# A change to a kernel

A Trainium2 kernel in raw Bass. Each change is traced through the code before it is run; then its result is given, and at the end why.

## The inputs

The reference program's inputs, by name, type and shape:

~~~text
x: float32 [16, 64, 256]
ctx_768: float32 [16, 1024, 192]
L0_xattn_Wq: float32 [256, 256]
L0_xattn_bq: float32 [256]
L0_xattn_Wk: float32 [256, 192]
L0_xattn_bk: float32 [256]
L0_xattn_Wv: float32 [256, 192]
L0_xattn_bv: float32 [256]
L0_attn_w_qkv: float32 [256, 768]
L0_attn_ln_w: float32 [256]
L0_attn_w_proj: float32 [256, 256]
L0_ffn_gate_w: float32 [8, 256]
L0_ffn_w1: float32 [8, 256, 704]
L0_ffn_w2: float32 [8, 704, 256]
L0_ffn_w3: float32 [8, 256, 704]
L0_ffn_sw1: float32 [256, 384]
L0_ffn_sw2: float32 [384, 256]
L0_ffn_sw3: float32 [256, 384]
L1_xattn_Wq: float32 [256, 256]
L1_xattn_bq: float32 [256]
L1_xattn_Wkv: float32 [512, 192]
L1_xattn_bkv: float32 [512]
L1_xattn_Wo: float32 [256, 256]
L1_xattn_bo: float32 [256]
L1_attn_attention_mask: int32 [4, 512]
L1_attn_ln_attn_g: float32 [256]
L1_attn_ln_attn_b: float32 [256]
L1_attn_Wq: float32 [256, 256]
L1_attn_bq: float32 [256]
L1_attn_Wk: float32 [256, 256]
L1_attn_bk: float32 [256]
L1_attn_Wv: float32 [256, 256]
L1_attn_bv: float32 [256]
L1_attn_ln_conv_g: float32 [256]
L1_attn_ln_conv_b: float32 [256]
L1_attn_conv_w: float32 [256, 64, 4]
L1_attn_conv_b: float32 [256]
L1_attn_ln_boom_g: float32 [256]
L1_attn_ln_boom_b: float32 [256]
L1_attn_Wb: float32 [1024, 256]
L1_attn_bb: float32 [1024]
L1_attn_Wu: float32 [256, 1024]
L1_attn_bu: float32 [256]
L1_ffn_router_W: float32 [256, 8]
L1_ffn_router_b: float32 [8]
L1_ffn_W1: float32 [8, 256, 1024]
L1_ffn_b1: float32 [8, 1024]
L1_ffn_W2: float32 [8, 1024, 256]
L1_ffn_b2: float32 [8, 256]
L2_xattn_Wq: float32 [256, 512]
L2_xattn_Wk: float32 [192, 512]
L2_xattn_Wv: float32 [192, 512]
L2_xattn_Wo: float32 [512, 256]
L2_xattn_bo: float32 [256]
L2_attn_theta_log: float32 [128]
L2_attn_nu_log: float32 [128]
L2_attn_gamma_log: float32 [128]
L2_attn_B_re: float32 [128, 256]
L2_attn_B_im: float32 [128, 256]
L2_attn_C_re: float32 [256, 128]
L2_attn_C_im: float32 [256, 128]
L2_attn_D: float32 [256]
L2_ffn_Wg: float32 [256, 8]
L2_ffn_bg: float32 [8]
L2_ffn_W1: float32 [8, 256, 1024]
L2_ffn_W2: float32 [8, 256, 1024]
L2_ffn_W3: float32 [8, 1024, 256]
L3_xattn_Wq: float32 [256, 512]
L3_xattn_Wk: float32 [192, 512]
L3_xattn_Wv: float32 [192, 512]
L3_xattn_Wo: float32 [512, 256]
L3_xattn_bo: float32 [256]
L3_attn_in_proj_w: float32 [256, 1024]
L3_attn_conv_w: float32 [512, 1, 3]
L3_attn_conv_b: float32 [512]
L3_attn_x_proj_w: float32 [512, 544]
L3_attn_dt_proj_w: float32 [512, 512]
L3_attn_dt_proj_b: float32 [512]
L3_attn_out_proj_w: float32 [512, 256]
L3_attn_A_log: float32 [512, 16]
L3_attn_D_param: float32 [512]
L3_ffn_k0: bool [512, 1024]
L3_ffn_k1: bool [1024, 1024]
L3_ffn_k2: bool [1024, 256]
L3_ffn_s0: float32 []
L3_ffn_s1: float32 []
L3_ffn_s2: float32 []
~~~

## The kernel

This version passes the check below. Parts that the changes do not touch are left out, as marked.

~~~python
import concourse.bass as bass
from concourse import mybir
from contextlib import ExitStack
F32 = mybir.dt.float32
BF16 = mybir.dt.bfloat16
U8 = mybir.dt.uint8
I32 = mybir.dt.int32
ALU = mybir.AluOpType
ACT = mybir.ActivationFunctionType
AX = mybir.AxisListType
P = 128
B, S, D = 16, 64, 256
T = B * S
NT = T // P
DC = D // P
SK, CC = 1024, 192
C1 = CC - P
KT = SK // P
HALF = 512
# ... lines 20 to 35 left out
        self.chip, self.nc = chip, chip.nc
# ... lines 37 to 46 left out
    def sbuf(self, *shape, dtype=F32):
        self.chip.names = n = self.chip.names + 1
        return self.stack.enter_context(self.nc.sbuf_tensor(f"buf{n}", list(shape), dtype))
    def psum(self, *shape):
        self.chip.names = n = self.chip.names + 1
        return self.stack.enter_context(self.nc.psum_tensor(f"acc{n}", list(shape), F32))
    def sems(self, n):
        return [self.mine.pop() for _ in range(n)]
# ... lines 55 to 63 left out
def begin(chip, X, xn, xnT, ident, loads, sets=()):
    layer_norm(chip, X, xnT, ident, keep=xn, sets=sets, loads=loads)
class Chain:
    def __init__(self, eng, sem, base=0):
        self.eng, self.sem, self.base, self.n = eng, sem, base, 0
    def link(self, ins):
        self.n += 1
        ins.then_inc(self.sem, 1)
        self.eng.wait_ge(self.sem, self.base + self.n)
def layer_norm(chip, src, dstT, ident, eps=1e-5, keep=None, gain=None, sets=(), loads=()):
# ... lines 74 to 80 left out
        turned = [[st.psum(P, HALF) for h in range(2)] for c in range(DC)]
# ... lines 82 to 154 left out
def matmul_jobs(chip, jobs, loads, setup=None, nbanks=6, then=None):
# ... lines 156 to 161 left out
        turn, counts = [], {"act": 0, "dve": 0}
        for _, _, on, _ in jobs:
# ... lines 164 to 222 left out
def is_scalar_engine(eng):
    return eng.engine == mybir.EngineType.Activation
def halves(h):
    return slice(h * HALF, (h + 1) * HALF)
# ... lines 227 to 230 left out
        def sb(*shape):
            chip.names = n = chip.names + 1
            return es.enter_context(nc.sbuf_tensor(f"lru{n}", list(shape), F32))
# ... lines 234 to 290 left out
        jobs = []
        for dst, wt in ((re[0], Bre), (im[0], Bim)):
# ... lines 293 to 321 left out
        jobs = []
# ... lines 323 to 348 left out
        turned, written = st.sems(2)
# ... lines 350 to 368 left out
    def sb(*shape, dtype=F32):
        chip.names = n = chip.names + 1
        return es.enter_context(chip.nc.sbuf_tensor(f"buf{n}", list(shape), dtype))
    return sb
def tile(j):
    return slice(j * P, (j + 1) * P)
def binary_mlp(chip, X, xn, xnT, ident, w):
    F = 1024
    FC = F // P
    with ExitStack() as es:
        sb = buffers(chip, es)
# ... lines 380 to 411 left out
        jobs = []
        for n, (wt, src, kc, dst) in enumerate(((W0, xnT, DC, h1), (W1, h1, FC, h2))):
# ... lines 414 to 425 left out
def conv_pool_mlp(chip, X, xn, xnT, ident, w):
    K, F = 4, 1024
    FC = F // P
    PAD = K - 1
    with ExitStack() as es:
        sb = buffers(chip, es)
# ... lines 432 to 434 left out
        Wb, Wu, W = sb(P, DC, F), sb(P, FC, D), sb(P, 3, DC, D)
# ... lines 436 to 461 left out
        layer_norm(chip, H, aT, ident, gain=(w["ln_attn_g"], w["ln_attn_b"]))
# ... lines 463 to 501 left out
        layer_norm(chip, H, aT, ident, gain=(w["ln_boom_g"], w["ln_boom_b"]))
        g = sb(P, FC, T)
        jobs = []
# ... lines 505 to 510 left out
        jobs = []
# ... lines 512 to 520 left out
def peeled(eng, n, first=1, last=0):
# ... lines 522 to 528 left out
def route(chip, X, xn, xnT, ident, gate, gate_bias, K, share, w, choice, chosen, loads):
    nc = chip.nc
    with ExitStack() as es:
        sb = buffers(chip, es)
# ... lines 533 to 538 left out
        jobs = []
# ... lines 540 to 547 left out
        with Stage(chip) as st:
# ... lines 549 to 558 left out
            def _(dve):
                c = Chain(dve, steps)
                L = logits[:, :, :]
# ... lines 562 to 586 left out
def routed_experts(chip, X, xn, xnT, ident, choice, chosen, K, tables, width, gated, loads_of, shared=None):
    nc = chip.nc
    bias = not gated
# ... lines 590 to 592 left out
    RING = 4
    with ExitStack() as es:
        sb = buffers(chip, es)
        pos, picked = sb(P, NT, E), sb(P, NT, E)
        before = sb(P, NT + 1, E)
# ... lines 598 to 601 left out
        row, scale = sb(P, K, NT), sb(P, K, NT)
# ... lines 603 to 609 left out
        jobs = [([(ones[:, :], before[:, NT, :])], (P, E), "dve", copy_out(count[:, :])),
                ([(tri[:, :], chosen[:, :, :].rearrange(flat)), (ones[:, :], before[:, 0:NT, :].rearrange(flat))],
                 (P, NT * E), "dve", copy_out(pos[:, :, :].rearrange(flat)))]
        matmul_jobs(chip, jobs, [], setup=prefixes)
# ... lines 614 to 878 left out
        sb = buffers(chip, es)
# ... lines 880 to 897 left out
        sb = buffers(chip, es)
# ... lines 899 to 909 left out
def capacity_experts(chip, X, xn, xnT, ident, w):
# ... lines 911 to 916 left out
    K = 2
    RING = 4
    with ExitStack() as es:
        sb = buffers(chip, es)
        choice, chosen, gate, gb = sb(P, NT, E), sb(P, NT, E), sb(P, DC, E), sb(1, E)
        slot, before, spill = sb(P, NT, E), sb(P, NT, E), sb(P, NT, E)
        tri, ones, firsts = sb(P, P), sb(P, P), sb(P, 3 * E)
        row, scale = sb(P, K, NT), sb(P, K, NT)
# ... lines 925 to 960 left out
        jobs = [([(tri[:, :], chosen[:, :, :].rearrange(flat)), (ones[:, :], before[:, :, :].rearrange(flat))],
                 (P, NT * E), "dve", copy_out(slot[:, :, :].rearrange(flat)))]
        matmul_jobs(chip, jobs, [], setup=prefixes, then={"dve": places})
# ... lines 964 to 1139 left out
def attend_context(chip, X, q0, q1, out0, out1, out_bias, ones, w, heads, ident):
    nc = chip.nc
    HT = min(heads, 2)
    R = HT * S
    N = heads // HT
# ... lines 1145 to 1148 left out
    K1 = q1.shape[0]
    NB = 2 if N > 1 else 4
    with Stage(chip) as st:
        ctx = [st.sbuf(P, KT, CC) for _ in range(NB)]
        ct0, ct1 = [st.sbuf(P, SK) for _ in range(NB)], [st.sbuf(K1, SK) for _ in range(NB)]
        a0, a1 = [st.sbuf(P, heads, S) for _ in range(NB)], [st.sbuf(K1, heads, S) for _ in range(NB)]
        probs = [st.sbuf(R, SK) for _ in range(2)]
        probsT = [st.sbuf(P, KT, R) for _ in range(2)]
        mixed = [st.sbuf(R, CC) for _ in range(2)]
        m0, m1 = st.sbuf(P, heads, P), st.sbuf(C1, heads, P)
        negmax, total, inverse = st.sbuf(R, 4), st.sbuf(R, 4), st.sbuf(R, 4)
        acc_s = [st.psum(R, SK) for _ in range(2)]
        acc_t = st.psum(P, KT, R)
        acc_o = st.psum(R, HALF)
        acc_my = st.psum(P, HALF)
        acc_m0, acc_m1, acc_y = acc_my[:, 0:R], acc_my[0:C1, R:2 * R], acc_my[:, D:2 * D]
        ctx_in = st.sems(NB)
# ... lines 1166 to 1258 left out
        def _(act):
            def body(i, u, g):
                if live(g, 0):
# ... lines 1262 to 1266 left out
                    act.activation(probs[u % 2][:, :], acc_s[u % 2][:, :], ACT.Exp, bias=negmax[:, u % 4:u % 4 + 1],
                                   accum_out=total[:, u % 4:u % 4 + 1]).then_inc(probs_ready, 1)
                if live(g, 3):
                    v = (u - 3) % U
                    h0, at = v % N * HT, (v // N) % 2 * S
# ... lines 1272 to 1280 left out
        def _(dve):
# ... lines 1282 to 1284 left out
            def body(i, u, g):
# ... lines 1286 to 1294 left out
                if live(g, 4) and (u - 4) % PAIR == PAIR - 1:
                    p = i * (U // PAIR) + (u - 3 - PAIR) // PAIR
                    at = bass.ds(p, 1)
# ... lines 1298 to 1311 left out
def one_head_xattn(chip, X, xn, xnT, ident, w):
    with ExitStack() as es:
        sb = buffers(chip, es)
        qT, q0, q1 = sb(P, DC, T), sb(P, 1, T), sb(C1 + 1, 1, T)
        Wq, Wk, bq = sb(P, DC, D), sb(P, DC, CC + 1), sb(P, DC)
        out0, out1, bv, ones = sb(P, 1, D), sb(C1, 1, D), sb(1, D), sb(1, P)
# ... lines 1318 to 1320 left out
        jobs = []
        for m in range(DC):
            for h in range(2):
                def write(eng, acc, m=m, h=h):
# ... lines 1325 to 1327 left out
        jobs = []
# ... lines 1329 to 1334 left out
def attend_eight(chip, X, q0, q1, out0, out1, bias, w, ident):
    nc = chip.nc
    HEADS = 8
    UNITS, PAIRS, ROUNDS = B * 4, B * 2, B // 2
    L = D
    with Stage(chip) as st:
        ctx = [st.sbuf(P, KT, CC) for _ in range(2)]
        ct0, ct1 = [st.sbuf(P, SK) for _ in range(2)], [st.sbuf(P, HALF) for _ in range(2)]
        probs = [st.sbuf(P, SK) for _ in range(2)]
        probsT = [st.sbuf(P, KT, 2 * P) for _ in range(2)]
        m0, m1 = [st.sbuf(P, HEADS, P) for _ in range(2)], [st.sbuf(P, HEADS // 2, P) for _ in range(2)]
        negmax, total, inverse = st.sbuf(P, 4), st.sbuf(P, 4), st.sbuf(P, 4)
        acc_s = [st.psum(P, SK) for _ in range(2)]
# ... lines 1348 to 1350 left out
        keys_in, ctx_in = st.sems(2), st.sems(2)
# ... lines 1352 to 1373 left out
        def _(pe):
            def score(u):
                b, r = u // 4, u % 4
                x, s = b % 2, acc_s[u % 2]
                if r == 0:
                    pe.wait_ge(keys_in[x], 48 * (b // 2) + 48)
                if u >= 2:
                    pe.wait_ge(exp_done, u - 1)
                for h in range(2):
                    pe.matmul(s[:, halves(h)], q0[:, b, 2 * r:2 * r + 2, :], ct0[x][:, halves(h)],
                              start=True, stop=False)
                for h in range(2):
                    at = slice(h * C1, h * C1 + C1)
                    ins = pe.matmul(s[:, halves(h)], q1[at, b, 2 * r:2 * r + 2, :], ct1[x][at, :],
                                    start=False, stop=True)
                ins.then_inc(scored, 1)
            def turn(u):
                pe.wait_ge(normed, u + 1)
                if u:
                    pe.wait_ge(turned_copied, u)
                for k in range(KT):
                    ins = pe.transpose(acc_t[:, k, :], probs[u % 2][:, tile(k)], ident[:, :])
                ins.then_inc(turned, 1)
            def mix(p):
                x, y = p // 2 % 2, p % 2
                if y == 0:
                    pe.wait_ge(ctx_in[x], 16 * (p // 4) + 16)
                pe.wait_ge(turned_copied, 2 * p + 2)
                if p:
                    pe.wait_ge(mixed_copied, p)
                for k in range(KT):
                    pe.matmul(acc_m[:, 0:2 * P], ctx[x][:, k, 0:P], probsT[y][:, k, :], start=(k == 0),
                              stop=(k == KT - 1))
                for k in range(KT):
                    for s in range(2):
                        ins = pe.matmul(acc_m[s * C1:s * C1 + C1, 2 * P:3 * P], ctx[x][:, k, P:CC],
                                        probsT[y][:, k, tile(s)], start=(k == 0),
                                        stop=(k == KT - 1))
                ins.then_inc(mixed, 1)
            def project(g):
                pe.wait_ge(mixed_copied, 4 * g + 4)
                if g:
                    pe.wait_ge(added, g)
                for h in range(HEADS):
                    pe.matmul(acc_y[:, 0:L], m0[g % 2][:, h, :], out0[:, h, :], start=(h == 0), stop=False)
                for h in range(HEADS // 2):
                    ins = pe.matmul(acc_y[:, 0:L], m1[g % 2][:, h, :], out1[:, h, :], start=False,
                                    stop=(h == HEADS // 2 - 1))
                ins.then_inc(y_filled, 1)
# ... lines 1423 to 1435 left out
        def _(act):
            def exponent(u):
                act.wait_ge(max_ready, u + 1)
                if u >= 2:
                    act.wait_ge(turned, u - 1)
                act.activation(probs[u % 2][:, :], acc_s[u % 2][:, :], ACT.Exp, bias=negmax[:, u % 4:u % 4 + 1],
                               accum_out=total[:, u % 4:u % 4 + 1]).then_inc(exp_done, 1)
            def keep(p):
                g, e, at = p // 4, p % 2, p // 2 % 2 * S
                act.wait_ge(mixed, p + 1)
                if g >= 2 and p % 4 == 0:
                    act.wait_ge(y_filled, g - 1)
                act.copy(m0[g % 2][:, 4 * e:4 * e + 4, at:at + S],
                         acc_m[:, 0:2 * P].rearrange("p (h s) -> p h s", s=S))
                act.copy(m1[g % 2][:, 2 * e:2 * e + 2, at:at + S],
                         acc_m[:, 2 * P:3 * P].rearrange("p (h s) -> p h s", s=S)).then_inc(mixed_copied, 1)
# ... lines 1452 to 1458 left out
        def _(dve):
            def largest(u):
                dve.wait_ge(scored, u + 1)
                dve.tensor_reduce(negmax[:, u % 4:u % 4 + 1], acc_s[u % 2][:, :], AX.X, ALU.max, negate=True
                                  ).then_inc(max_ready, 1)
            def normalise(u):
                v = slice(u % 4, u % 4 + 1)
                dve.wait_ge(exp_done, u + 1)
                dve.reciprocal(inverse[:, v], total[:, v]).then_inc(inverse_ready, 1)
                dve.wait_ge(inverse_ready, u + 1)
                dve.tensor_scalar(probs[u % 2][:, :], probs[u % 2][:, :], inverse[:, v], None, ALU.mult
                                  ).then_inc(normed, 1)
            def keep(u):
                p, x = u // 2, u % 2
                dve.wait_ge(turned, u + 1)
                if p >= 2:
                    dve.wait_ge(mixed, p - 1)
                dve.tensor_copy(probsT[p % 2][:, :, tile(x)], acc_t[:, :, :]).then_inc(turned_copied, 1)
            def add(g):
                if g == 0:
                    dve.wait_ge(biased, 1)
                dve.wait_ge(y_filled, g + 1)
                dve.tensor_tensor(X[:, g, :], X[:, g, :], acc_y[:, 0:L], ALU.add).then_inc(added, 1)
# ... lines 1482 to 1493 left out
def eight_head_xattn(chip, X, xn, xnT, ident, w):
    HEADS, DH = 8, 64
    INNER = HEADS * DH
    MC = INNER // P
    with ExitStack() as es:
        sb = buffers(chip, es)
        q0, q1 = sb(P, B, HEADS, S), sb(P, B, HEADS, S)
        out0, out1, bias = sb(P, HEADS, D), sb(P, HEADS // 2, D), sb(P, D)
        with ExitStack() as inner:
            ib = buffers(chip, inner)
            qT, Wq = ib(P, MC, T), ib(P, DC, INNER)
            WkT, WvT, Wo = ib(P, MC, 2 * P), ib(P, MC, CC), ib(P, MC, D)
# ... lines 1506 to 1509 left out
            for m in range(MC):
                for h in range(2):
                    def write(eng, acc, m=m, h=h):
# ... lines 1513 to 1520 left out
            for i in range(MC):
                for t, qd in enumerate((q0, q1)):
                    for h in range(2):
                        for e in range(2):
                            at = slice(e * DH, e * DH + DH)
                            def write(eng, acc, qd=qd, n=2 * i + e, h=h):
                                dst = qd[:, 8 * h:8 * h + 8, n, :]
                                src = acc.rearrange("p (b s) -> p b s", s=S)
                                return eng.copy(dst, src) if is_scalar_engine(eng) else eng.tensor_copy(dst, src)
                            jobs.append(([(WkT[at, i, tile(t)], qT[at, i, halves(h)])], (P, HALF),
                                         ("act", "dve")[e], write))
            for i in range(MC):
                for e in range(2):
                    at = slice(e * DH, e * DH + DH)
                    jobs.append(([(WvT[at, i, 0:P], Wo[at, i, :])], (P, D), ("act", "dve")[e],
                                 copy_out(out0[:, 2 * i + e, :])))
            for i in range(MC):
                for e in range(2):
                    at, to = slice(e * DH, e * DH + DH), slice(i % 2 * C1, i % 2 * C1 + C1)
                    jobs.append(([(WvT[at, i, P:CC], Wo[at, i, :])], (to, D), ("act", "dve")[e],
                                 copy_out(out1[to, i // 2 * 2 + e, :])))
            matmul_jobs(chip, jobs, [])
        attend_eight(chip, X, q0, q1, out0, out1, bias, w, ident)
def sixteen_head_xattn(chip, X, xn, xnT, ident, w):
    nc = chip.nc
    HEADS, DH = 16, 16
# ... lines 1547 to 1576 stand in the diff
            probsT = st.sbuf(P, RING, KT, P)
            total, inverse = st.sbuf(P, RING), st.sbuf(P, 4)
            negmax = st.sbuf(P, 4)
            spread, scale, scaled = st.sbuf(P, P), st.sbuf(P, P), st.sbuf(P, P)
            mT = [st.sbuf(P, DC, P) for _ in range(2)]
            acc_s = [st.psum(P, SK) for _ in range(2)]
            acc_t = st.psum(P, KT, P)
            acc_kv = st.psum(P, HALF)
# ... lines 1585 to 1603 stand in the diff
                                   ).then_inc(biased, 1)
                for q in range(QUADS):
                    pool.wait_ge(inverse_ready, q + 1)
                    if q:
                        pool.wait_ge(mixed, q)
                    pool.tensor_tensor(spread[:, :].rearrange("p (r d) -> p r d", r=4),
                                       inverse[:, :].unsqueeze(2).broadcast_to([P, 4, 2 * DH]),
                                       own[:, :].unsqueeze(1).broadcast_to([P, 4, 2 * DH]), ALU.mult
                                       ).then_inc(spread_ready, 1)
            early = [acc_kv[:, :], acc_t[:, 0:4, :].rearrange("p k r -> p (k r)"),
                     acc_t[:, 4:8, :].rearrange("p k r -> p (k r)")]
            def bank(n):
# ... lines 1616 to 1653 stand in the diff
                        pe.wait_ge(turned_copied, u)
                    for k in range(KT):
                        ins = pe.transpose(acc_t[:, k, :], probs[u % 4][:, tile(k)], ident[:, :])
# ... lines 1657 to 1672 stand in the diff
                    pe.wait_ge(mixed_ready, 4 * g + 4)
# ... lines 1674 to 1734 stand in the diff
                    dve.wait_ge(turned, u + 1)
                    if u >= RING and u % 4 == 0:
                        dve.wait_ge(mixed, (u - RING) // 4 + 1)
                    dve.tensor_copy(probsT[:, u % RING, :, :], acc_t[:, :, :]).then_inc(turned_copied, 1)
                def invert(q):
                    c = 4 * q % RING
                    dve.wait_ge(exp_done, 4 * q + 4)
                    if q:
                        dve.wait_ge(spread_ready, q)
                    dve.reciprocal(inverse[:, :], total[:, c:c + 4]).then_inc(inverse_ready, 1)
                def finish(q):
                    b, c = q // 2, q % 2
                    g, at = b // 2, b % 2 * S
                    dve.wait_ge(mixed, q + 1)
                    dve.tensor_copy(scale[:, :], acc_scale).then_inc(scale_ready, 1)
                    dve.wait_ge(scale_ready, q + 1)
                    dve.tensor_tensor(scaled[:, :], acc_o, scale[:, :], ALU.mult).then_inc(scaled_ready, 1)
# ... lines 1752 to 1759 stand in the diff
                    dve.wait_ge(y_filled, g + 1)
                    dve.tensor_tensor(X[:, g, :], X[:, g, :], acc_y, ALU.add).then_inc(added, 1)
                for d in range(DUOS + 3):
# ... lines 1763 to 1777 stand in the diff
    e = (1 - np.cos((np.arange(n) + 0.5) * np.pi / n)) / 2
    fit = np.polynomial.Polynomial.fit(e, np.log1p(e) / e, 9, domain=[0, 1]).convert()
    return [float(c) for c in fit.coef]
def selective_scan(chip, X, xn, xnT, ident, w):
    nc = chip.nc
    CH, NS = 512, 16
    C = CH // P
    with ExitStack() as es:
        sb = buffers(chip, es)
        u, gate, delta = (sb(P, C, T) for _ in range(3))
        brows = sb(P, NT, NS)
        A, Dp, cw, cb, dtb = sb(P, NS, C), sb(P, C), sb(P, C, 3), sb(P, C), sb(P, C)
        Wo = sb(P, C, D)
        early = es.enter_context(ExitStack())
        Wx, Wdt = (buffers(chip, early)(P, C, n) for n in (CH + 2 * NS, CH))
        rows_dram = nc.dram_tensor("state_rows", [NS, T], F32, kind="Internal").ap()
        with ExitStack() as inner:
            ib = buffers(chip, inner)
            up, Win = ib(P, C, B, S + 2), ib(P, DC, 2 * CH)
            begin(chip, X, xn, xnT, ident,
                  [(Win[:, :, :], w["in_proj_w"]), (cw[:, :, :], w["conv_w"]), (cb[:, :], w["conv_b"]),
                   (A[:, :, :], w["A_log"]), (Dp[:, :], w["D_param"]), (dtb[:, :], w["dt_proj_b"]),
                   (Wx[:, :, :], w["x_proj_w"]), (Wdt[:, :, :], w["dt_proj_w"]), (Wo[:, :, :], w["out_proj_w"])],
                  [(up[:, :, :, 0:1], 0.0), (up[:, :, :, S + 1:S + 2], 0.0)])
            jobs = []
            for m in range(2 * C):
                for h in range(2):
                    def write(eng, acc, m=m, h=h):
# ... lines 1806 to 1828 left out
        with ExitStack() as inner:
# ... lines 1830 to 1841 left out
            with Stage(chip) as st:
# ... lines 1843 to 1845 left out
                filled, magnitude, exp_done, links, du_ready, turned, copied, rows_turned, kept = st.sems(9)
# ... lines 1847 to 1853 left out
                def _(pe):
                    for n in range(2 * C):
                        m, h = n // 2, n % 2
                        if n >= 4:
                            pe.wait_ge(exp_done, n - 3)
# ... lines 1859 to 1865 left out
                    for m in range(C):
# ... lines 1867 to 1871 left out
                        ins.then_inc(turned, 1)
                @block.scalar
                def _(act):
                    for n in range(2 * C):
# ... lines 1876 to 1879 left out
                        act.activation(em, acc_z[n % 4][:, :], ACT.Abs, bias=dtb[:, m:m + 1]).then_inc(magnitude, 1)
                        act.wait_ge(magnitude, n + 1)
                        act.activation(em, em, ACT.Exp, scale=-1.0).then_inc(exp_done, 1)
                    act.wait_ge(rows_turned, 1)
                    act.copy(brows[:, :, :], acc_rows[:, :, 0:NS])
                    for m in range(C):
                        act.wait_ge(turned, m + 1)
# ... lines 1887 to 1889 left out
                def _(dve):
                    chain = Chain(dve, links)
                    for m in range(C):
                        em, pm, z = (t[:, m, :] for t in (e, p, delta))
                        dve.wait_ge(exp_done, 2 * m + 2)
# ... lines 1895 to 1901 left out
        with Stage(chip) as st:
# ... lines 1903 to 1906 left out
            rows_in = st.sems(2)
            cleared, diag_ready, exp_done, driven, scanned, out_ready, summed, kept = st.sems(8)
# ... lines 1909 to 1966 left out
            def _(dve):
# ... lines 1968 to 1986 left out
                def keep(g):
                    for y in range(2):
                        c = 2 * g + y
                        dve.wait_ge(summed, 2 * NS * g + 2 * NS - 1 + y)
                        dve.scalar_tensor_tensor(out=u[:, c, :], in0=u[:, c, :], scalar=Dp[:, c:c + 1], in1=acc_y[y][:, :],
                                                 op0=ALU.mult, op1=ALU.add).then_inc(kept, 1)
                    for y in range(2):
                        c = 2 * g + y
                        dve.wait_ge(kept, c + 1)
                        dve.tensor_tensor(u[:, c, :], u[:, c, :], gate[:, c, :], ALU.mult)
# ... lines 1997 to 2004 left out
        jobs = []
        for j in range(NT):
            def write(eng, acc, j=j):
# ... lines 2008 to 2010 left out
def turn_to_features(chip, pairs, ident):
    with Stage(chip) as st:
        banks = [st.psum(P, HALF) for _ in range(6)]
        turned, act_done, dve_done = st.sems(3)
# ... lines 2015 to 2039 left out
def local_attention(chip, X, xn, xnT, ident, w):
    nc = chip.nc
    DH = 16
    N = D // DH // 2
    BL = 2
    ROUNDS = B // BL
    with ExitStack() as es:
        sb = buffers(chip, es)
        v = sb(S, B, D)
        qT, kT, Wp = sb(P, DC, T), sb(P, DC, T), sb(P, DC, D)
        pairs_mask, own, causal = sb(P, N // DC, 2), sb(P, 2 * DH), sb(P, S)
        with ExitStack() as inner:
            ib = buffers(chip, inner)
            W, lnw = ib(P, DC, 3 * D), ib(P, D)
# ... lines 2054 to 2088 left out
        with Stage(chip) as st:
            a = [st.sbuf(P, N, 2, S) for _ in range(2)]
            sc = [st.sbuf(P, N, S) for _ in range(2)]
            probsT = [st.sbuf(S, N, P) for _ in range(2)]
            mx, total = ([st.sbuf(P, N) for _ in range(2)] for _ in range(2))
            spread = [st.sbuf(P, D) for _ in range(2)]
            values = [st.sbuf(S, D) for _ in range(2)]
            scale, scaled = st.sbuf(P, D), st.sbuf(P, D)
            mT = st.sbuf(P, DC, P)
            acc_s = [st.psum(P, N, S) for _ in range(2)]
            acc_t = st.psum(S, N, P)
            acc_o, acc_y = st.psum(P, HALF), st.psum(P, HALF)
# ... lines 2101 to 2192 left out
            def _(act):
                def body(i, x, g):
# ... lines 2195 to 2197 left out
                    if live(g, 1):
# ... lines 2199 to 2201 left out
                        act.copy(probsT[(x + 1) % 2][:, :, :], acc_t[:, :, :]).then_inc(turned_copied, 1)
                steps(act, body)
            @block.vector
            def _(dve):
                dve.memset(total[0][:, :], 0.0).then_inc(always, 1)
                def body(i, x, g):
                    if live(g, 0):
                        t, m = sc[x % 2], mx[x % 2]
                        c = Chain(dve, score_steps, g * 2)
                        dve.wait_ge(scored, g + 1)
                        if later(g, 2):
                            dve.wait_ge(turned, g - 1)
# ... lines 2214 to 2219 left out
                    if live(g, 1):
                        y = (x + 1) % 2
                        c = Chain(dve, norm_steps, g * 2 - 2)
                        dve.wait_ge(exp_done, g)
# ... lines 2224 to 2227 left out
                        dve.tensor_tensor(spread[y][:, :].rearrange("p (r d) -> p r d", r=N),
                                          total[y][:, :].unsqueeze(2).broadcast_to([P, N, 2 * DH]),
                                          own[:, :].unsqueeze(1).broadcast_to([P, N, 2 * DH]), ALU.mult
                                          ).then_inc(spread_ready, 1)
                    if live(g, 2):
                        y = x % 2
                        dve.wait_ge(mixed_filled, g - 1)
                        dve.tensor_copy(scale[:, :], acc_scale).then_inc(scale_ready, 1)
                        dve.wait_ge(scale_ready, g - 1)
                        dve.tensor_tensor(scaled[:, :], acc_mixed, scale[:, :], ALU.mult).then_inc(scaled_ready, 1)
                        dve.wait_ge(scaled_ready, g - 1)
                        if y == 0 and later(g, 4):
                            dve.wait_ge(y_filled, i - 1)
                        by_side = scaled[:, :].rearrange("p (c x s) -> p c x s", c=DC, x=2)
                        dve.tensor_tensor(mT[:, :, y * S:(y + 1) * S], by_side[:, :, 0, :], by_side[:, :, 1, :], ALU.add
                                          ).then_inc(mixed_ready, 1)
                        if y == 1:
                            at = bass.ds(i - 1, 1)
                            dve.wait_ge(y_filled, i)
                            dve.tensor_tensor(X[:, at, :].rearrange("p o d -> p (o d)"),
                                              X[:, at, :].rearrange("p o d -> p (o d)"), acc_y[:, 0:D], ALU.add
                                              ).then_inc(added, 1)
                steps(dve, body)
def program(nc, w, out, stages):
    chip = Chip(nc)
    with ExitStack() as es:
        X = es.enter_context(nc.sbuf_tensor("x_tokens", [P, NT, D], F32))
        xn = es.enter_context(nc.sbuf_tensor("xn_tokens", [P, NT, D], F32))
        xnT = es.enter_context(nc.sbuf_tensor("xn_features", [P, DC, T], F32))
        ident = es.enter_context(nc.sbuf_tensor("identity", [P, P], F32))
        zeros = chip.zeros = es.enter_context(nc.sbuf_tensor("zeros", [P, D], F32))
        chip.sent_rows = nc.dram_tensor("rows_sent", [TILES * P, D], F32, kind="Internal").ap()
        chip.done_rows = nc.dram_tensor("rows_done", [TILES * P, D], F32, kind="Internal").ap()
        slots = E * int(T / E * 1.25)
        chip.slots_sent = nc.dram_tensor("slots_sent", [slots + E * T, D], F32, kind="Internal").ap()
        chip.slots_done = nc.dram_tensor("slots_done", [slots + 1, D], F32, kind="Internal").ap()
        chip.slots_early = nc.dram_tensor("slots_early", [slots - slots // E + 1, D], F32, kind="Internal").ap()
        chip.sent, chip.done = (r.rearrange("(n p) d -> n p d", p=P) for r in (chip.sent_rows, chip.done_rows))
        with Stage(chip) as st:
            loaded, zeroed = st.sems(2)
# ... lines 2268 to 2278 left out
        def sub(prefix):
            own = {k[len(prefix):]: v for k, v in w.items() if k.startswith(prefix)}
# ... lines 2281 to 2293 left out
def layouts(inputs):
# ... lines 2295 to 2310 left out
    def cols(v):
        return v.reshape(-1, P).T
    p = "L1_attn_"
    o[p + "conv_w"] = a[p + "conv_w"].reshape(4, 64, 64, 4).transpose(0, 2, 3, 1)
    o[p + "conv_b"] = cols(a[p + "conv_b"])
    for n in ("conv", "attn", "boom"):
        for x in "gb":
            o[f"{p}ln_{n}_{x}"] = cols(a[f"{p}ln_{n}_{x}"])
    for x in "qkv":
        o[p + "W" + x] = kpn(a[p + "W" + x].T)
        o[p + "b" + x] = cols(a[p + "b" + x])
    o[p + "inv_len"] = (1.0 / np.arange(1, S + 1)).astype(np.float32)
    o[p + "Wb"], o[p + "Wu"] = kpn(a[p + "Wb"].T), kpn(a[p + "Wu"].T)
    o[p + "bb"], o[p + "bu"] = cols(a[p + "bb"]), a[p + "bu"].reshape(1, D)
    c = a["ctx_768"]
    o["ctx"], o["ctxT"] = c.reshape(B, KT, P, CC).transpose(0, 2, 1, 3), c.transpose(0, 2, 1)
    p = "L0_xattn_"
    o[p + "Wq"], o[p + "bq"] = kpn(a[p + "Wq"].T), cols(a[p + "bq"])
    o[p + "Wk"] = kpn(np.concatenate([a[p + "Wk"], a[p + "bk"].reshape(D, 1)], axis=1))
    o[p + "Wv"], o[p + "bv"] = a[p + "Wv"].T, a[p + "bv"].reshape(1, D)
    for p in ("L2_xattn_", "L3_xattn_"):
        o[p + "Wq"], o[p + "Wo"], o[p + "bo"] = kpn(a[p + "Wq"]), kpn(a[p + "Wo"]), a[p + "bo"]
        wkT = a[p + "Wk"].T
        o[p + "WkT"] = kpn(np.concatenate([wkT, wkT[:, P:CC]], axis=1))
        o[p + "WvT"] = kpn(a[p + "Wv"].T)
    p = "L1_xattn_"
# ... lines 2337 to 2346 stand in the diff
    o[p + "own_channels"] = np.repeat(own, DH, axis=1)
    q = "L0_attn_"
    for n in ("pairs_mask", "own_channels"):
        o[q + n] = o[p + n]
    o[q + "causal"] = np.where(np.arange(S)[None] <= np.arange(P)[:, None] % S, 0.0, -1e30).astype(np.float32)
    o[q + "w_qkv"], o[q + "w_proj"], o[q + "ln_w"] = kpn(a[q + "w_qkv"]), kpn(a[q + "w_proj"]), a[q + "ln_w"]
    p = "L3_attn_"
    for n in ("in_proj_w", "x_proj_w", "dt_proj_w", "out_proj_w"):
        o[p + n] = kpn(a[p + n])
    for n in ("conv_b", "dt_proj_b", "D_param"):
        o[p + n] = cols(a[p + n])
    o[p + "conv_w"] = a[p + "conv_w"].reshape(4, P, 3).transpose(1, 0, 2)
    o[p + "A_log"] = a[p + "A_log"].reshape(4, P, 16).transpose(1, 2, 0)
    lower = np.tril(np.ones((E, E), np.float32), -1).reshape(E * E)
    def per_expert(m):
        return m.reshape(E, -1, P, m.shape[-1]).transpose(0, 2, 1, 3)
    p = "L0_ffn_"
    o[p + "lower"] = o["L1_ffn_lower"] = o["L2_ffn_lower"] = lower
    o[p + "gate_w"] = kpn(a[p + "gate_w"].T)
    o[p + "w1"], o[p + "w3"] = per_expert(a[p + "w1"]), per_expert(a[p + "w3"])
    whole = a[p + "w2"].shape[1] // P * P
# ... lines 2368 to 2402 left out
~~~

## The check

Each version is built for the chip and then run in the instruction-level simulator with its race detector on. The run must end, and the outputs must be finite and agree with the reference within bounds. A version can fail by a data race, a semaphore race, a deadlock, NaN or inf, wrong values, a read of memory that it has not written, or a refusal by the build. The simulator fills memory that was never written with NaN and refuses most reads of bytes that still belong to an earlier tile.

## Change 1, to the kernel above

~~~diff
--- before.py
+++ after.py
@@ -1547,30 +1547,37 @@
     DUOS, QUADS, ROUNDS = B * 4, B * 2, B // 2
     JOBS = 8
     RING = 8
-    K1 = C1 + 1
     with ExitStack() as es:
         sb = buffers(chip, es)
-        a, Wq, bq = sb(P, B, DC, 2, S), sb(P, DC, D), sb(P, DC)
-        Wk0, Wk1, Wv0, Wv1 = sb(P, D), sb(K1, D), sb(P, D), sb(K1, D)
-        Wo, bias = sb(P, DC, D), sb(P, D)
-        side, own = sb(P, 2), sb(P, 2 * DH)
+        a, Wq, bq = sb(P, B, DC, 2, 2, S), sb(P, DC, D), sb(P, DC)
+        Wk0, Wv0, Wkv1 = sb(P, D), sb(P, D), sb(P, D)
+        Wo, bias, bk, bv = sb(P, DC, D), sb(P, D), sb(P, DC), sb(P, DC)
+        side, own, shift = sb(P, 4), sb(P, 2 * DH), sb(P, DC, 4)
         begin(chip, X, xn, xnT, ident,
-              [(Wq[:, :, :], w["Wq"]), (bq[:, :], w["bq"]), (Wk0[:, :], w["Wk"][0:P]), (Wk1[:, :], w["Wk"][P:CC + 1]),
-               (Wv0[:, :], w["Wv"][0:P]), (Wv1[:, :], w["Wv"][P:CC + 1]), (Wo[:, :, :], w["Wo"]),
-               (bias[:, :], w["bo"].partition_broadcast(P)), (side[:, :], w["side"]), (own[:, :], w["own_channels"])])
+              [(Wq[:, :, :], w["Wq"]), (bq[:, :], w["bq"]), (Wk0[:, :], w["Wk"][0:P]), (Wkv1[0:C1, :], w["Wk"][P:CC]),
+               (Wv0[:, :], w["Wv"][0:P]), (Wkv1[C1:P, :], w["Wv"][P:CC]), (Wo[:, :, :], w["Wo"]),
+               (bias[:, :], w["bo"].partition_broadcast(P)), (side[:, :], w["side"]), (own[:, :], w["own_channels"]),
+               (bk[:, :], w["bk"]), (bv[:, :], w["bv"])])
+        def shifts(dve, chain):
+            for m in range(DC):
+                chain.link(dve.tensor_scalar(shift[:, m, :], side[:, :], bq[:, m:m + 1], None, ALU.mult))
         jobs = []
         for m in range(DC):
             for h in range(2):
                 def write(eng, acc, m=m, h=h):
                     src = acc.rearrange("p (b s) -> p b s", s=S)
-                    for t in range(2):
-                        ins = eng.tensor_scalar(a[:, 8 * h:8 * h + 8, m, t, :], src, bq[:, m:m + 1], side[:, t:t + 1],
-                                                ALU.add, ALU.mult)
+                    for t in range(4):
+                        dst = a[:, 8 * h:8 * h + 8, m, t // 2, t % 2, :]
+                        if is_scalar_engine(eng):
+                            ins = eng.activation(dst, src, ACT.Identity, bias=shift[:, m, t:t + 1], scale=side[:, t:t + 1])
+                        else:
+                            ins = eng.tensor_scalar(dst, src, bq[:, m:m + 1], side[:, t:t + 1], ALU.add, ALU.mult)
                     return ins
-                jobs.append(([(Wq[:, k, tile(m)], xnT[:, k, halves(h)]) for k in range(DC)], (P, HALF), "dve", write))
-        matmul_jobs(chip, jobs, [])
+                jobs.append(([(Wq[:, k, tile(m)], xnT[:, k, halves(h)]) for k in range(DC)], (P, HALF),
+                             ("dve", "act")[h], write))
+        matmul_jobs(chip, jobs, [], setup=shifts)
         with Stage(chip) as st:
-            ct0, ct1 = [st.sbuf(P, SK) for _ in range(2)], [st.sbuf(K1, SK) for _ in range(2)]
+            ct0, ct1 = ([st.sbuf(P, SK) for _ in range(2)] for _ in range(2))
             kT = [st.sbuf(P, DC, SK) for _ in range(2)]
             v = [st.sbuf(P, KT, D) for _ in range(2)]
             probs = [st.sbuf(P, SK) for _ in range(4)]
@@ -1585,19 +1592,21 @@
             acc_oy = st.psum(P, HALF)
             acc_o, acc_scale, acc_y = acc_oy[:, 0:P], acc_oy[:, P:2 * P], acc_oy[:, 2 * P:4 * P]
             ctx_in = st.sems(2)
-            (ones_ready, scored, max_ready, exp_done, turned, turned_copied, mixed, inverse_ready, spread_ready,
-             scale_ready, scaled_ready, mixed_ready, y_filled, added, kv_filled, kv_ready, biased) = st.sems(17)
+            (scored, max_ready, exp_done, turned, turned_copied, mixed, inverse_ready, spread_ready,
+             scale_ready, scaled_ready, mixed_ready, y_filled, added, kv_filled, kv_ready, biased) = st.sems(16)
             block = st.block()
+            def place(u):
+                return 2 * (1 - u % 2) + u // 2 % 2
             @block.sync
             def _(sync):
                 st.clear_other_set(sync)
-                sync.wait_ge(ones_ready, 2)
                 for b in range(B):
                     x = b % 2
                     if b >= 2:
                         sync.wait_ge(kv_filled, JOBS * b - JOBS)
                     sync.dma_start(ct0[x][:, :], w["ctxT"][b, 0:P]).then_inc(ctx_in[x], 16)
-                    sync.dma_start(ct1[x][0:C1, :], w["ctxT"][b, P:CC]).then_inc(ctx_in[x], 16)
+                    for g in range(2):
+                        sync.dma_start(ct1[x][g * C1:g * C1 + C1, :], w["ctxT"][b, P:CC]).then_inc(ctx_in[x], 16)
             @block.gpsimd
             def _(pool):
                 pool.tensor_tensor(X[:, :, :], X[:, :, :], bias[:, :].unsqueeze(1).broadcast_to([P, NT, D]), ALU.add
@@ -1616,38 +1625,55 @@
                 return early[n % 3] if n < JOBS else acc_kv[:, :]
             @block.tensor
             def _(pe):
-                def project(n):
-                    x, t, acc = n // JOBS % 2, n % JOBS, bank(n)
-                    if t == 0:
-                        pe.wait_ge(ctx_in[x], 32 * (n // JOBS // 2) + 32)
+                def bank_free(n):
                     if n >= JOBS:
                         pe.wait_ge(kv_ready, n)
                     elif n >= 3:
                         pe.wait_ge(kv_ready, n - 2)
-                    if t < 4:
-                        m, h = t // 2, t % 2
-                        pe.matmul(acc, Wk0[:, tile(m)], ct0[x][:, halves(h)], start=True, stop=False)
-                        ins = pe.matmul(acc, Wk1[:, tile(m)], ct1[x][:, halves(h)], start=False, stop=True)
-                    else:
-                        for s in range(2):
-                            k = (t - 4) * 2 + s
-                            pe.matmul(acc[:, s * D:(s + 1) * D], ct0[x][:, tile(k)], Wv0[:, :], start=True, stop=False)
-                            ins = pe.matmul(acc[:, s * D:(s + 1) * D], ct1[x][:, tile(k)], Wv1[:, :],
-                                            start=False, stop=True)
+                def keys_wide(n, start):
+                    i, x = n % JOBS // 2, n // JOBS % 2
+                    return pe.matmul(bank(n), Wk0[:, tile(i // 2)], ct0[x][:, halves(i % 2)], start=start, stop=not start)
+                def keys_rest(n, start):
+                    i, x = n % JOBS // 2, n // JOBS % 2
+                    return pe.matmul(bank(n), Wkv1[0:C1, tile(i // 2)], ct1[x][0:C1, halves(i % 2)], start=start,
+                                     stop=not start)
+                def values_rest(n):
+                    i, x = n % JOBS // 2, n // JOBS % 2
+                    for s in range(2):
+                        pe.matmul(bank(n)[:, s * D:(s + 1) * D], ct1[x][C1:P, tile(2 * i + s)], Wkv1[C1:P, :],
+                                  start=(s == 0), stop=False)
+                def values_wide(n):
+                    i, x = n % JOBS // 2, n // JOBS % 2
+                    for s in range(2):
+                        ins = pe.matmul(bank(n)[:, s * D:(s + 1) * D], ct0[x][:, tile(2 * i + s)], Wv0[:, :],
+                                        start=False, stop=(s == 1))
                     ins.then_inc(kv_filled, 1)
-                def score(d):
-                    b = d // 4
+                def open_keys(n):
+                    if n % JOBS == 0:
+                        pe.wait_ge(ctx_in[n // JOBS % 2], 48 * (n // JOBS // 2) + 48)
+                    bank_free(n)
+                    keys_wide(n, True)
+                def scores(d):
+                    b, c, sub = d // 4, d % 4 // 2, d % 2
+                    n = JOBS + 2 * d
+                    more = d < DUOS - 4
+                    def score(g, h):
+                        at = slice(g * C1, g * C1 + C1)
+                        return pe.matmul(acc_s[1 - g][:, halves(h)], a[at, b, c, sub, :, :],
+                                         kT[b % 2][at, c, halves(h)], start=True, stop=True)
                     if d % 4 == 0:
-                        pe.wait_ge(kv_ready, JOBS * b + JOBS)
+                        pe.wait_ge(kv_ready, JOBS * b + JOBS - 1)
+                    if more:
+                        keys_rest(n, False).then_inc(kv_filled, 1)
                     if d:
                         pe.wait_ge(exp_done, 2 * d)
-                    for h in range(2):
-                        for e in range(2):
-                            r = d % 4 * 2 + e
-                            at = slice(r % 4 * 32, r % 4 * 32 + 32)
-                            ins = pe.matmul(acc_s[e][:, halves(h)], a[at, b, r // 4, :, :],
-                                            kT[b % 2][at, r // 4, halves(h)], start=True, stop=True)
-                    ins.then_inc(scored, 1)
+                    score(1, 0)
+                    score(0, 0)
+                    score(1, 1).then_inc(scored, 1)
+                    score(0, 1).then_inc(scored, 1)
+                    if more:
+                        bank_free(n + 1)
+                        values_rest(n + 1)
                 def turn(u):
                     pe.wait_ge(exp_done, u + 1)
                     if u:
@@ -1657,16 +1683,20 @@
                     ins.then_inc(turned, 1)
                 def mix(q):
                     b, c = q // 2, q % 2
+                    if c == 0:
+                        pe.wait_ge(kv_ready, JOBS * b + JOBS)
                     pe.wait_ge(turned_copied, 4 * q + 4)
                     if q:
                         pe.wait_ge(mixed_ready, q)
-                    if b and b % 2 == 0 and c == 0:
-                        pe.wait_ge(added, b // 2)
+                    if q and q % 4 == 0:
+                        pe.wait_ge(added, q // 4)
                     for k in range(KT):
-                        for t in range(4):
+                        for i in range(4):
+                            u = 4 * q + i
+                            t = place(u)
                             c0 = c * P + t * 2 * DH
                             pe.matmul(acc_o[t * 2 * DH:(t + 1) * 2 * DH, :], v[b % 2][:, k, c0:c0 + 2 * DH],
-                                      probsT[:, (4 * q + t) % RING, k, :], start=(k == 0), stop=(k == KT - 1))
+                                      probsT[:, u % RING, k, :], start=(k == 0), stop=(k == KT - 1))
                     pe.wait_ge(spread_ready, q + 1)
                     pe.matmul(acc_scale, spread[:, :], ident[:, :], start=True, stop=True).then_inc(mixed, 1)
                 def output(g):
@@ -1674,61 +1704,64 @@
                     for c in range(DC):
                         ins = pe.matmul(acc_y, mT[g % 2][:, c, :], Wo[:, c, :], start=(c == 0), stop=(c == DC - 1))
                     ins.then_inc(y_filled, 1)
-                pe.wait_ge(ones_ready, 2)
-                for n in range(JOBS):
-                    project(n)
+                for n in range(0, JOBS, 2):
+                    open_keys(n)
+                    bank_free(n + 1)
+                    keys_rest(n, False).then_inc(kv_filled, 1)
+                    values_rest(n + 1)
+                    values_wide(n + 1)
+                open_keys(JOBS)
                 for d in range(DUOS + 3):
                     if d < DUOS:
-                        score(d)
+                        scores(d)
                     if d < DUOS - 4:
-                        project(JOBS + 2 * d)
+                        values_wide(JOBS + 2 * d + 1)
+                    if 1 <= d <= DUOS:
+                        turn(2 * d - 2)
+                    if d >= 3 and d % 2 == 1:
+                        mix((d - 3) // 2)
                     if d >= 10 and d % 8 == 2:
                         output((d - 10) // 8)
-                    if 1 <= d <= DUOS:
-                        turn(2 * d - 2)
-                    if d < DUOS - 4:
-                        project(JOBS + 2 * d + 1)
-                    if d >= 3 and d % 2 == 1:
-                        mix((d - 3) // 2)
+                    if d + 1 < DUOS - 4:
+                        open_keys(JOBS + 2 * d + 2)
                     if 1 <= d <= DUOS:
                         turn(2 * d - 1)
             @block.scalar
             def _(act):
                 def project_out(n):
-                    x, t, acc = n // JOBS % 2, n % JOBS, bank(n)
+                    x, i, acc = n // JOBS % 2, n % JOBS // 2, bank(n)
                     act.wait_ge(kv_filled, n + 1)
-                    if t < 4:
-                        if t == 0 and n >= 2 * JOBS:
-                            act.wait_ge(scored, (n // JOBS - 1) * 4)
-                        act.copy(kT[x][:, t // 2, halves(t % 2)], acc).then_inc(kv_ready, 1)
+                    if n % 2 == 0:
+                        if i == 0 and n >= 2 * JOBS:
+                            act.wait_ge(scored, (n // JOBS - 1) * 8)
+                        act.activation(kT[x][:, i // 2, halves(i % 2)], acc, ACT.Identity, bias=bk[:, i // 2:i // 2 + 1]
+                                       ).then_inc(kv_ready, 1)
                     else:
-                        if t == 4 and n >= 2 * JOBS:
+                        if i == 0 and n >= 2 * JOBS:
                             act.wait_ge(mixed, (n // JOBS - 1) * 2)
-                        k = (t - 4) * 2
-                        act.copy(v[x][:, k:k + 2, :], acc.rearrange("p (k d) -> p k d", k=2)).then_inc(kv_ready, 1)
+                        act.copy(v[x][:, 2 * i:2 * i + 2, :], acc.rearrange("p (k d) -> p k d", k=2)).then_inc(kv_ready, 1)
                 def exponent(u):
                     act.wait_ge(max_ready, u + 1)
                     if u >= 4:
                         act.wait_ge(turned, u - 3)
                     if u >= RING and u % 4 == 0:
                         act.wait_ge(inverse_ready, (u - RING) // 4 + 1)
+                    sum_at = u // 4 % 2 * 4 + place(u)
                     act.activation(probs[u % 4][:, :], acc_s[u % 2][:, :], ACT.Exp, bias=negmax[:, u % 4:u % 4 + 1],
-                                   accum_out=total[:, u % RING:u % RING + 1]).then_inc(exp_done, 1)
+                                   accum_out=total[:, sum_at:sum_at + 1]).then_inc(exp_done, 1)
                 for n in range(JOBS):
                     project_out(n)
                 for d in range(DUOS):
                     if d < DUOS - 4:
                         project_out(JOBS + 2 * d)
                     exponent(2 * d)
-                    exponent(2 * d + 1)
                     if d < DUOS - 4:
                         project_out(JOBS + 2 * d + 1)
+                    exponent(2 * d + 1)
             @block.vector
             def _(dve):
-                for x in range(2):
-                    dve.memset(ct1[x][C1:K1, :], 1.0).then_inc(ones_ready, 1)
                 def largest(u):
-                    dve.wait_ge(scored, u // 2 + 1)
+                    dve.wait_ge(scored, u + 1)
                     dve.tensor_reduce(negmax[:, u % 4:u % 4 + 1], acc_s[u % 2][:, :], AX.X, ALU.max, negate=True
                                       ).then_inc(max_ready, 1)
                 def keep(u):
@@ -1752,8 +1785,8 @@
                     dve.wait_ge(scaled_ready, q + 1)
                     if g >= 2 and q % 4 == 0:
                         dve.wait_ge(y_filled, g - 1)
-                    dve.tensor_tensor(mT[g % 2][:, c, at:at + S], scaled[:, 0:S], scaled[:, S:2 * S], ALU.add
-                                      ).then_inc(mixed_ready, 1)
+                    dve.scalar_tensor_tensor(out=mT[g % 2][:, c, at:at + S], in0=scaled[:, 0:S], scalar=bv[:, c:c + 1],
+                                             in1=scaled[:, S:2 * S], op0=ALU.add, op1=ALU.add).then_inc(mixed_ready, 1)
                 def add(g):
                     if g == 0:
                         dve.wait_ge(biased, 1)
@@ -1763,15 +1796,16 @@
                     if d < DUOS:
                         largest(2 * d)
                         largest(2 * d + 1)
+                    if 1 <= d <= DUOS:
+                        keep(2 * d - 2)
+                    if d >= 3 and d % 2 == 1:
+                        finish((d - 3) // 2)
                     if d >= 10 and d % 8 == 2:
                         add((d - 10) // 8)
                     if 1 <= d <= DUOS:
-                        keep(2 * d - 2)
-                    if d >= 3 and d % 2 == 1:
-                        invert((d - 3) // 2)
-                        finish((d - 3) // 2)
-                    if 1 <= d <= DUOS:
                         keep(2 * d - 1)
+                    if d >= 2 and d % 2 == 0 and (d - 2) // 2 < QUADS:
+                        invert((d - 2) // 2)
 def log1p_coefficients():
     import numpy as np
     n = 64
@@ -2337,10 +2371,10 @@
     H1, DH = 16, 16
     o[p + "Wq"], o[p + "bq"] = kpn(a[p + "Wq"].T), cols(a[p + "bq"])
     wkv, bkv = a[p + "Wkv"].reshape(H1, 2, DH, CC), a[p + "bkv"].reshape(H1, 2, DH)
-    o[p + "Wk"] = np.concatenate([wkv[:, 0].reshape(D, CC).T, bkv[:, 0].reshape(1, D)])
-    o[p + "Wv"] = np.concatenate([wkv[:, 1].reshape(D, CC).T, bkv[:, 1].reshape(1, D)])
+    for n, x in enumerate("kv"):
+        o[p + "W" + x], o[p + "b" + x] = wkv[:, n].reshape(D, CC).T, cols(bkv[:, n].reshape(D))
     o[p + "Wo"], o[p + "bo"] = kpn(a[p + "Wo"].T), a[p + "bo"]
-    side = np.arange(P)[:, None] // DH % 2 == np.arange(2)[None]
+    side = np.arange(P)[:, None] // DH % 4 == np.arange(4)[None]
     o[p + "side"] = (side * DH ** -0.5).astype(np.float32)
     o[p + "pairs_mask"] = (np.arange(P)[:, None] // DH == np.arange(P // DH)[None]).astype(np.float32).reshape(P, 4, 2)
     own = (np.arange(P)[:, None] // S == np.arange(2)[None]).astype(np.float32)
~~~

### Trace

1. Hunks in order.
 - Setup: `a` gains a 2x2 side axis, `K1` goes, `Wkv1` stacks key rows 0:64 and value rows 64:128, and `bk`, `bv`, `shift` and a 4-column `side` are new. Projection writes split between DVE and ACT.
 - Semaphores: `ones_ready` is dropped and `place(u)` added. `ct1` is loaded twice, so `ctx_in` rises by 48 per batch.
 - PE: `project` becomes `keys_wide`, `keys_rest`, `values_rest` and `values_wide`. Even jobs are now keys and odd jobs values. `scored` rises twice per duo, and the loop order changes.
 - ACT: `project_out` follows the new parity, `sum_at` uses `place`, and value job `JOBS + 2 * d + 1` moves between the two exponents.
 - DVE: the memsets go, `bv` is added in `finish`, and the loop is reordered with `invert` on even `d`.
 - Layouts: `Wk`, `bk`, `Wv`, `bv` and `side` are reshaped.

2. Space and new operands. `a` goes from 16 to 32 KiB per partition. The large buffers come to about 32 (`a`) + 8 (weights) + 25.5 (tokens, identity, zeros) + 16 (`ct`) + 16 (`kT`) + 16 (`v`) + 16 (`probs`) + 32 (`probsT`) + 4 = 166 KiB, well under 208. `bk`, `bv` and `bq` are [P, 2], which matches `cols`. All 128 rows of `Wkv1` are loaded in two halves. `ct1` rows 0:64 and 64:128 each have a DMA, and 3 x 16 = 48 matches `48 * (n // JOBS // 2) + 48`. The ones row is no longer read, so dropping `ones_ready` with both of its waits leaves no reader behind.

3. Does ACT read `shift` before DVE has written it? The DVE writes are linked through `setup=shifts`; the ordering towards ACT lies in the omitted lines of `matmul_jobs`. This place stays undecided and carries no weight.

4. Does `start=(s == 0)` lose half of the value bank? In `values_rest(9)`, s=0 clears the written bits of the whole 2 KiB bank on all four quadrants. The s=1 matmul then finds columns 256:512 clear and overwrites them, and `values_wide` adds to both halves. The Trainium skill's PSUM page gives this as the workable form for two groups in one bank with disjoint columns.

5. Row tiles. `score(1, h)` uses rows 64:128 into `acc_s[0]`, and `score(0, h)` uses rows 0:64 into `acc_s[1]`, so neighbouring matmuls target different banks. `keys_rest(n)` on rows 0:64 and `values_rest(n + 1)` on rows 64:128 share `acc_kv` in the steady loop, but `bank_free(n + 1)` waits for `kv_ready` >= n + 1 between them, which means the copy of job n is done. In the prologue their banks differ: n % 3 against (n + 1) % 3.

6. Units and columns. `place` for u % 4 = 0, 1, 2, 3 gives 2, 0, 3, 1, a permutation. Unit 2d reads `acc_s[0]`, filled by g=1 (partitions 64:128), so slots 2 and 3 fit. `largest(2d)` waits for `scored` >= 2d + 1, met by `score(1, 1)`; the TensorE page says matmuls complete in order.

7. `acc_oy` holds `acc_o`, `acc_scale` and `acc_y` in one bank. mix(4) at d=11 waits for `added` >= 1, and output(0) at d=10 waits for `mixed_ready` >= 4, so PE writes and DVE reads of that bank alternate.

8. Sums. exponent(8) waits for `inverse_ready` >= 1. invert(0) runs on DVE at d=2 and needs `exp_done` >= 4, which is exponent(3) at d=1. invert(1) at d=4 needs spread 0. All precede their users.

9. Now the wait that guards reuse of `v[x]`. The old value jobs began at t == 4, so job 20 was the first to rewrite `v[0]`, at d = (20 - 8) / 2 = 6. It waited for `mixed` >= 2, and mix(1) runs at d=5: the wait lay behind its supplier. In the new numbering i = n % 8 // 2, so the first value job of batch 2 is n = 17. ACT reaches it at d = 4 through `project_out(JOBS + 2 * d + 1)`. Does the wait still come after its supplier?

10. ACT at d=4 runs project_out(16), exponent(8), project_out(17), exponent(9). project_out(16) waits for `kv_filled` >= 17 and `scored` >= 8; scores(0..3) supply 8 and keys_rest(16) precedes scores(4), so it passes. project_out(17) waits for `kv_filled` >= 18, then, as i == 0 and 17 >= 16, for `act.wait_ge(mixed, (17 // 8 - 1) * 2)`, that is `mixed` >= 2.

11. Who raises `mixed` to 2? Only the last matmul of each `mix(q)` increments it. PE calls `mix((d - 3) // 2)` at odd d: mix(0) at d=3, mix(1) at d=5. At the end of PE's d=4 turn, `mixed` can be at most 1.

12. Can PE reach d=5? At d=4, scores(4) passes `kv_ready` >= 15 and `exp_done` >= 8, and bank_free(17) needs `kv_ready` >= 17, which project_out(16) gives. values_rest(17), values_wide(17) and turn(6) follow. Then, as 5 < 60, `open_keys(JOBS + 2 * d + 2)` is open_keys(18). Its `bank_free(18)` is `pe.wait_ge(kv_ready, 18)`, which needs project_out(17) complete. ACT holds project_out(17) until `mixed` >= 2. The cycle is closed.

13. Is there another supplier or a way round? Only ACT's project_out calls increment `kv_ready`, and ACT is in order. Even without open_keys(18), scores(5) waits for `exp_done` >= 10, which needs exponent(9), queued behind project_out(17) on ACT. mix(1) also needs `turned_copied` >= 8, from turn(7), the last call of PE's d=4 turn, behind the same blocked wait. The cycle is fixed by program order, so it holds on every schedule.

14. Other parts. `finish` adds `bv` as a [P, 1] scalar with both tensor inputs at partition 0, a legal operand set. The job counts agree: keys_rest(n) brings `kv_filled` to n + 1 and values_wide(n + 1) brings it to n + 2.

15. Weighing. The ordering of `shift` is hidden and at most a possible fault. The cycle at d=4 is certain: ACT waits in project_out(17) for mix(1), while PE waits in open_keys(18) for project_out(17). The forecast is a deadlock in this layer on its third batch, with DVE, Pool and DMA work stopping behind it.

Verdict before the run: it deadlocks (chance of passing: 3 in 100).

### Result

The version deadlocked.

~~~text
DeadlockException: Deadlock detected!
simulate(): machine quiescent with 11 timeline(s) still parked — deadlock:
  Core 0: SP waits for PE, PE waits for ACT, ACT waits for SP.
  The program has branches, so an instruction said to be still to come may never run.
  Core 0: SP is stuck at I-3884 (DMACopy, kernel.py:1607): stage_1_8 (Sem132) is 18 and must be >= 24. PE I-4246 (Matmult, kernel.py:1638) would add 1, but comes 10 instructions after I-4235, where PE is stuck; 109 more instructions would add to it.
  Core 0: PE is stuck at I-4235 (Matmult, kernel.py:1635): stage_1_7 (Sem131) is 17 and must be >= 18. ACT I-7431 (TensorCopy, kernel.py:1742) would add 1, but ACT is stuck at it; 110 more instructions would add to it.
  Core 0: ACT is stuck at I-7431 (TensorCopy, kernel.py:1742): stage_1_16 (Sem140) is 1 and must be >= 2. SP I-9886 (DMACopy, kernel.py:97) would add 16, but comes 122 instructions after I-3884, where SP is stuck; 151 more instructions would add to it.
  Core 0: DVE is stuck at I-8109 (TensorCopy, kernel.py:1771): stage_1_18 (Sem142) is 7 and must be >= 8. SP I-9055 (DMACopy, kernel.py:93) would add 16, but comes 56 instructions after I-3884, where SP is stuck; 195 more instructions would add to it.
  Core 0: PL is stuck at I-3937 (EventSemaphore, just before kernel.py:1618): stage_1_15 (Sem139) is 1 and must be >= 2.
~~~

## Trying a fix

Steps 9 to 13 found this fault. ACT's Sem140 is `mixed`, 1 of 2; PE's Sem131 is `kv_ready`, 17 of 18; SP's Sem132 is `kv_filled`, 18 of 24. A third `v` buffer removes the early dependence on mix(1) and keeps the new order.

~~~diff
--- before.py
+++ after.py
@@ -1580,5 +1580,5 @@
             ct0, ct1 = ([st.sbuf(P, SK) for _ in range(2)] for _ in range(2))
             kT = [st.sbuf(P, DC, SK) for _ in range(2)]
-            v = [st.sbuf(P, KT, D) for _ in range(2)]
+            v = [st.sbuf(P, KT, D) for _ in range(3)]
             probs = [st.sbuf(P, SK) for _ in range(4)]
             probsT = st.sbuf(P, RING, KT, P)
@@ -1696,5 +1696,5 @@
                             t = place(u)
                             c0 = c * P + t * 2 * DH
-                            pe.matmul(acc_o[t * 2 * DH:(t + 1) * 2 * DH, :], v[b % 2][:, k, c0:c0 + 2 * DH],
+                            pe.matmul(acc_o[t * 2 * DH:(t + 1) * 2 * DH, :], v[b % 3][:, k, c0:c0 + 2 * DH],
                                       probsT[:, u % RING, k, :], start=(k == 0), stop=(k == KT - 1))
                     pe.wait_ge(spread_ready, q + 1)
@@ -1738,7 +1738,8 @@
                                        ).then_inc(kv_ready, 1)
                     else:
-                        if i == 0 and n >= 2 * JOBS:
-                            act.wait_ge(mixed, (n // JOBS - 1) * 2)
-                        act.copy(v[x][:, 2 * i:2 * i + 2, :], acc.rearrange("p (k d) -> p k d", k=2)).then_inc(kv_ready, 1)
+                        if i == 0 and n >= 3 * JOBS:
+                            act.wait_ge(mixed, (n // JOBS - 2) * 2)
+                        act.copy(v[n // JOBS % 3][:, 2 * i:2 * i + 2, :],
+                                 acc.rearrange("p (k d) -> p k d", k=2)).then_inc(kv_ready, 1)
                 def exponent(u):
                     act.wait_ge(max_ready, u + 1)
~~~

Batch 2 writes `v[2]` without a wait. Batch 3 first reuses `v[0]` at job 25, d=8, and waits for `mixed` >= 2, which mix(1) supplies at d=5; later batches keep that distance. The copy and `mix` both index by batch modulo 3. The third buffer adds 8 KiB to about 166, under 208. Key reuse, `inverse_ready`, `turned` and `added` have earlier suppliers in the recount. The risk left is a wrong value or race in code after d=4, or the ordering of `shift`. Chance of passing: 88 in 100.

The patched version passed the check.

The run confirms the cure: the layer ends with correct values and no race, though the patched version was not run on a chip. The wait on `mixed` still guards each reuse of a `v` slot, one batch later, so no order is added, and the interleaving and the stacked `Wkv1` tile of the change stay. The patch gives up 8 KiB per partition. The three edits were tested together, none alone.

## Why change 1 failed

The rule comes from the code: each engine runs its waits in program order, so a reuse wait must not stand ahead of work that its own supplier needs.

Before the change the value jobs came last in each batch. The first rewrite of `v[0]`, job 20, fell at d=6, one iteration after `mix(1)`, and two buffers were enough.

A chip would hang too; the Trainium skill's page on debugging hangs lists unsatisfiable semaphore waits as a cause.

The trace in hindsight. One clause of step 10 is inexact: `keys_rest(16)` does not precede `scores(4)` but runs inside it, after its `kv_ready` >= 15 wait and ahead of its score matmuls; `project_out(16)` passes all the same. Steps 9, 11, 12 and 13 and the rest of step 10 decided the case and hold.

Step 3 rested on left-out lines: the order between the DVE writes of `shift` and ACT's reads. The patched version keeps that code and passed, so the check finds no race there. The code that steps 4, 5 and 7 cleared stands unchanged in the patched version.

To carry over. When jobs are renumbered or interleaved differently in a pipeline, recompute for each buffer-reuse wait the iteration in which it is first reached and the iteration in which its supplier runs, and check that the supplier does not need, through any engine, work that stands behind the wait.
